# A change to a kernel

A Trainium2 kernel in raw Bass. Each change is traced through the code before it is run; then its result is given, and at the end why.

## The reference

~~~python
import numpy as np
import jax
import jax.numpy as jnp
def _softmax(x, axis=-1):
    return jax.nn.softmax(x, axis=axis)
def _gelu(x):
    return jax.nn.gelu(x, approximate=True)
def _silu(x):
    return jax.nn.silu(x)
def _sigmoid(x):
    return jax.nn.sigmoid(x)
def _layernorm(x, axis=-1, eps=1e-05):
    m = jnp.mean(x, axis=axis, keepdims=True)
    v = jnp.var(x, axis=axis, keepdims=True)
    return (x - m) / jnp.sqrt(v + eps)
def _scatter_add(tgt, idx, src, axis=0):
    return tgt.at[idx].add(src)
def _segment_sum(src, seg, n):
    return jax.ops.segment_sum(src, seg, n)
kernel_name = 'mk_gnn_resnorm_d1_gnn_r32_a475a3'
def setup_inputs(seed: int=0):
    np.random.seed(seed)
    _w = jnp.asarray
    def _rec_inputs():
        import jax
        import jax.numpy as jnp
        _gk = jax.random.key(seed)
        x = -0.000202 + 1 * jax.random.normal(jax.random.fold_in(_gk, 1), (3125, 128), jnp.float32)
        _s = jax.random.randint(jax.random.fold_in(_gk, 2), (25000,), 0, 3125, jnp.int32)
        _d = jax.random.randint(jax.random.fold_in(_gk, 3), (25000,), 0, 3125, jnp.int32)
        _loop = jnp.arange(3125, dtype=jnp.int32)
        src = jnp.concatenate([_s, _d, _loop])
        dst = jnp.concatenate([_d, _s, _loop])
        _o = jnp.argsort(dst, stable=True)
        src = src[_o]
        dst = dst[_o]
        edge_attr_64 = 0.000189758 + 1.00013 * jax.random.normal(jax.random.fold_in(_gk, 11), (53125, 64), jnp.float32)
        return (x, src, dst, edge_attr_64)
    x, src, dst, edge_attr_64 = _rec_inputs()
    def _L0_gnn_setup():
        import jax, jax.numpy as jnp
        import numpy as np
        N_NODES = 50000
        N_EDGES = 25000
        IN_CH = 128
        HID = 128
        EDGE_DIM = 64
        N_LAYERS = 3
        BN_EPS = 1e-05
        LN_EPS = 1e-05
        def _layer_norm(x, g, b):
            mu = jnp.mean(x, axis=-1, keepdims=True)
            var = jnp.mean(jnp.square(x - mu), axis=-1, keepdims=True)
            return (x - mu) * jax.lax.rsqrt(var + LN_EPS) * g + b
        key = jax.random.key(seed)
        ks = jax.random.split(key, 16)
        s = 1.0 / np.sqrt(HID)
        inp = {'feature_vector': jax.random.normal(ks[0], (N_NODES, IN_CH), jnp.float32), 'adj_index': jax.random.randint(ks[1], (2, N_EDGES), 0, N_NODES, jnp.int64) if jax.config.jax_enable_x64 else jax.random.randint(ks[1], (2, N_EDGES), 0, N_NODES, jnp.int32), 'edge_vector': jax.random.normal(ks[2], (N_EDGES, EDGE_DIM), jnp.float32), 'eps': jnp.zeros((N_LAYERS,), jnp.float32), 'edge_W': jax.random.normal(ks[3], (N_LAYERS, EDGE_DIM, IN_CH), jnp.float32) * (1.0 / np.sqrt(EDGE_DIM)), 'edge_b': jnp.zeros((N_LAYERS, IN_CH), jnp.float32), 'W1': jax.random.normal(ks[4], (N_LAYERS, IN_CH, HID), jnp.float32) * s, 'b1': jnp.zeros((N_LAYERS, HID), jnp.float32), 'bn_g': jnp.ones((N_LAYERS, HID), jnp.float32), 'bn_b': jnp.zeros((N_LAYERS, HID), jnp.float32), 'bn_mean': jnp.zeros((N_LAYERS, HID), jnp.float32), 'bn_var': jnp.ones((N_LAYERS, HID), jnp.float32), 'W2': jax.random.normal(ks[5], (N_LAYERS, HID, HID), jnp.float32) * s, 'b2': jnp.zeros((N_LAYERS, HID), jnp.float32), 'ln_g': jnp.ones((HID,), jnp.float32), 'ln_b': jnp.zeros((HID,), jnp.float32)}
        return inp
    _L0_gnn_all = _L0_gnn_setup()
    _L0_gnn_in = {k: v for k, v in _L0_gnn_all.items() if k in ('eps', 'edge_W', 'edge_b', 'W1', 'b1', 'bn_g', 'bn_b', 'bn_mean', 'bn_var', 'W2', 'b2', 'ln_g', 'ln_b')}
    del _L0_gnn_all
    return {'x': x, 'src': src, 'dst': dst, 'edge_attr_64': edge_attr_64, 'L0_gnn_eps': _L0_gnn_in['eps'], 'L0_gnn_edge_W': _L0_gnn_in['edge_W'], 'L0_gnn_edge_b': _L0_gnn_in['edge_b'], 'L0_gnn_W1': _L0_gnn_in['W1'], 'L0_gnn_b1': _L0_gnn_in['b1'], 'L0_gnn_bn_g': _L0_gnn_in['bn_g'], 'L0_gnn_bn_b': _L0_gnn_in['bn_b'], 'L0_gnn_bn_mean': _L0_gnn_in['bn_mean'], 'L0_gnn_bn_var': _L0_gnn_in['bn_var'], 'L0_gnn_W2': _L0_gnn_in['W2'], 'L0_gnn_b2': _L0_gnn_in['b2'], 'L0_gnn_ln_g': _L0_gnn_in['ln_g'], 'L0_gnn_ln_b': _L0_gnn_in['ln_b']}
def reference(x, src, dst, edge_attr_64, L0_gnn_eps, L0_gnn_edge_W, L0_gnn_edge_b, L0_gnn_W1, L0_gnn_b1, L0_gnn_bn_g, L0_gnn_bn_b, L0_gnn_bn_mean, L0_gnn_bn_var, L0_gnn_W2, L0_gnn_b2, L0_gnn_ln_g, L0_gnn_ln_b):
    import jax
    import jax.numpy as jnp
    def _L0_gnn_ref(feature_vector, adj_index, edge_vector, eps, edge_W, edge_b, W1, b1, bn_g, bn_b, bn_mean, bn_var, W2, b2, ln_g, ln_b):
        import jax, jax.numpy as jnp
        import numpy as np
        N_NODES = 50000
        N_EDGES = 25000
        IN_CH = 128
        HID = 128
        EDGE_DIM = 64
        N_LAYERS = 3
        BN_EPS = 1e-05
        LN_EPS = 1e-05
        def _layer_norm(x, g, b):
            mu = jnp.mean(x, axis=-1, keepdims=True)
            var = jnp.mean(jnp.square(x - mu), axis=-1, keepdims=True)
            return (x - mu) * jax.lax.rsqrt(var + LN_EPS) * g + b
        src, dst = (adj_index[0], adj_index[1])
        n = feature_vector.shape[0]
        x = feature_vector
        for k in range(N_LAYERS):
            e = edge_vector @ edge_W[k] + edge_b[k]
            msg = jax.nn.relu(x[src] + e)
            agg = jax.ops.segment_sum(msg, dst, num_segments=n)
            z = (1.0 + eps[k]) * x + agg
            h = z @ W1[k] + b1[k]
            h = (h - bn_mean[k]) * jax.lax.rsqrt(bn_var[k] + BN_EPS) * bn_g[k] + bn_b[k]
            h = jax.nn.relu(h)
            x = h @ W2[k] + b2[k]
            x = jax.nn.relu(_layer_norm(x, ln_g, ln_b))
        return x
    edge_index = jnp.stack([src, dst])
    x = _layernorm(x + _L0_gnn_ref(x, edge_index, edge_attr_64, L0_gnn_eps, L0_gnn_edge_W, L0_gnn_edge_b, L0_gnn_W1, L0_gnn_b1, L0_gnn_bn_g, L0_gnn_bn_b, L0_gnn_bn_mean, L0_gnn_bn_var, L0_gnn_W2, L0_gnn_b2, L0_gnn_ln_g, L0_gnn_ln_b), axis=-1)
    return x
_drawn_inputs = setup_inputs
def setup_inputs(seed=0):
    import zlib
    import numpy as np
    out = dict(_drawn_inputs(seed))
    spreads = {'L0_gnn_eps': (0.0, 2.0),
     'L0_gnn_edge_b': (0.0, 0.1),
     'L0_gnn_b1': (0.0, 0.8),
     'L0_gnn_bn_g': (1.0, 0.2),
     'L0_gnn_bn_b': (0.0, 2.0),
     'L0_gnn_bn_mean': (0.0, 0.8),
     'L0_gnn_bn_var': (1.0, 0.2),
     'L0_gnn_b2': (0.0, 0.8),
     'L0_gnn_ln_g': (1.0, 0.2),
     'L0_gnn_ln_b': (0.0, 0.1)}
    factors = {}
    for name, (base, spread) in spreads.items():
        noise = np.random.default_rng([zlib.crc32(name.encode()), seed]).standard_normal(out[name].shape)
        drawn = base * np.exp(spread * noise) if base else spread * noise
        out[name] = jnp.asarray(drawn.astype(out[name].dtype))
    for name, factor in factors.items():
        out[name] = (out[name] * factor).astype(out[name].dtype)
    return out
~~~

## The kernel

This version passes the check below. Parts that the changes do not touch are left out, as marked.

~~~python
import concourse.bass as bass
from concourse import mybir
from contextlib import ExitStack
NODES, FEAT, EDGE_FEAT, LAYERS, EDGES = 3125, 128, 64, 3, 53125
EPS = 1e-5
P = 128
BANK_COLS = 512
QUAD = 4
BLOCK_QUADS = 4
BLOCK_TILES = QUAD * BLOCK_QUADS
BLOCK_EDGES = BLOCK_TILES * P
BODIES = -(-EDGES // (2 * BLOCK_EDGES))
BLOCKS = 2 * BODIES
EDGE_TILES = BLOCKS * BLOCK_TILES
EDGES_PAD = EDGE_TILES * P
QUADS = EDGE_TILES // QUAD
SORT_TILES = BODIES * BLOCK_TILES
LAYER_QUADS = BODIES * BLOCK_QUADS
NODE_TILE = -(-NODES // BLOCKS)
NODE_TILES = BLOCKS
NODES_PAD = NODE_TILES * NODE_TILE
SORT_WINDOW = 144
WINDOW = 64
# ... lines 24 to 27 left out
B2_PARTS = 3
VECS = 6
SLICES = 25
SLICE = NODES // SLICES
HALF = BLOCK_TILES // 2
FIRST = (0, 1, 2, 3, 5, 6, 8, 9, 11, 13, 14, 16, 17, 19, 21, 22)
SPAN = (3, 4, 4, 5, 4, 5, 5, 5, 5, 4, 5, 4, 5, 4, 3, 3)
SPANS = max(SPAN)
RUNS = (((0, 8), (0, 8), (0, 8), (1, 8), (3, 8)), ((8, 16), (8, 16), (8, 16), (8, 14), (8, 13)))
PAIRS = max(sum(b - a for a, b in runs) for runs in RUNS)
CHUNKS = ((0, 9), (9, 14), (14, SLICES))
CHUNK_OF_QUAD = (0, 1, 2, 2)
MIDDLE = 1562
SRT_COLS = LAYERS * FEAT + 2
HOT_COLS = QUAD * (SORT_WINDOW + WINDOW)
# ... lines 43 to 45 left out
C_MASK, C_FIRST, C_LOW, C_HIGH = 0, 256, 256 + SORT_TILES, 256 + SORT_TILES + SLICES
C_BASE, C_NODE = C_HIGH + SLICES, C_HIGH + SLICES + BODIES
C_COLS = C_NODE + SPANS
def node(l, t):
    return l * NODE_TILES + t + 1
def pair_at(t, k):
    runs = RUNS[t // HALF]
    return sum(b - a for a, b in runs[:k]) + t - runs[k][0]
def constants():
# ... lines 55 to 60 left out
        c[:, C_LOW + s] = held[0] * P
        c[:, C_HIGH + s] = (held[-1] + 1) * P
# ... lines 63 to 71 stand in the diff
        def sb(name, shape, dt=f32):
            return ctx.enter_context(nc.sbuf_tensor(name, shape, dt))
        def sem(name):
            return ctx.enter_context(nc.semaphore(name))
        def high(words, n):
            return words.bitcast(bf16)[:, 1:2 * n:2]
        def low(words, n):
            return words.bitcast(bf16)[:, 0:2 * n:2]
        xs = sb("xs", [P, NODE_TILES * FEAT])
# ... lines 81 to 99 left out
            return early_words[:, early[0] - n:early[0]].bitcast(dt) if dt != f32 else early_words[:, early[0] - n:early[0]]
        we = sb("we", [EDGE_FEAT, LAYERS, FEAT])
# ... lines 102 to 107 stand in the diff
        w2_all = sb("w2_all", [P, LAYERS, FEAT])
        b2_rows = first_use(2 * LAYERS * FEAT)[0:B2_PARTS, :].rearrange("p (l d) -> p l d", d=FEAT)
        b2_rest = first_use(2 * LAYERS * FEAT)[0:B2_PARTS, :].rearrange("p (l d) -> p l d", d=FEAT)
        b2_part = first_use(LAYERS * FEAT, bf16)[0:B2_PARTS, :].rearrange("p (l d) -> p l d", d=FEAT)
        b2_split = sb("b2_split", [B2_PARTS, 2 * LAYERS, FEAT], bf16)
        ones_b = sb("ones_b", [P, P], bf16)
# ... lines 114 to 129 left out
        tab = sb("tab", [P, C_COLS])
        src_i = sb("src_i", [P, EDGE_TILES], i32)
        dst_i = first_use(EDGE_TILES, i32)
        first_i = first_use(EDGE_TILES, i32)
        dst_f = sb("dst_f", [P, EDGE_TILES])
        first_f = first_use(EDGE_TILES)
# ... lines 136 to 142 stand in the diff
        misfits = sb("misfits", [P, 8])
        misfit = sb("misfit", [P, 1])
        ones = sb("ones", [P, 1])
        flag = sb("flag", [1, 1], i32)
# ... lines 147 to 154 left out
        relc = z_sum[:, 2 * SORT_TILES:2 * SORT_TILES + 2 * P]
# ... lines 156 to 168 stand in the diff
        attr_r = terms[:, 6:8, :]
        stage_p = terms[:, 0:6, :].rearrange("p (h k) e -> p h (k e)", h=2)
        one_s = xr[:, 0:SORT_TILES * SLICES // 2].bitcast(bf16).rearrange("p (c s) -> p c s", s=SLICES)
        less_s = region[:, 0:SORT_TILES * SLICES // 2].bitcast(bf16).rearrange("p (c s) -> p c s", s=SLICES)
# ... lines 173 to 176 left out
        ps = ctx.enter_context(nc.psum_tensor("ps", [P, 8 * BANK_COLS], f32))
        def bank(b, n=BANK_COLS):
            return ps[:, b * BANK_COLS:b * BANK_COLS + n]
# ... lines 180 to 193 left out
        xs_loaded = [sem(f"xs_loaded{n}") for n in range(len(CHUNKS))]
# ... lines 195 to 229 left out
        relB_loaded = [sem(f"relB_loaded{n}") for n in range(2)]
# ... lines 231 to 239 stand in the diff
        s_relu = sem("s_relu")
# ... lines 241 to 246 left out
        p_done = sem("p_done")
# ... lines 248 to 271 left out
        gg_taken = sem("gg_taken")
        g_msg = sem("g_msg")
        g_hot = sem("g_hot")
        g_used = sem("g_used")
        g_layer = sem("g_layer")
        g_step = sem("g_step")
        waits_passed = {name: sem(f"waits_passed_{name}") for name in ("sp", "pool", "act", "dve", "pe")}
        block = ctx.enter_context(nc.Block())
        def wait_alone(eng, name, semaphore, value):
            eng.wait_ge(semaphore, value)
            eng.sem_inc(waits_passed[name], 1)
# ... lines 283 to 299 left out
        def _(sp):
# ... lines 301 to 323 left out
            def store_hots(g):
                sp.wait_ge(hots_made, g + 1)
                sp.dma_start(hotrow[g * P:(g + 1) * P, :], hot_stage[:, :, :].rearrange("p q c -> p (q c)")
# ... lines 327 to 333 stand in the diff
            def load_terms(l, j, q):
# ... lines 335 to 340 left out
                if v >= 1:
                    sp.wait_ge(p_done, v * BLOCK_QUADS + q + 1)
                at = l * BLOCK_TILES * FEAT + q * QUAD * FEAT
                sp.dma_start(terms[:, BLOCK_QUADS + q, :], ep[j * P:(j + 1) * P, at:at + QUAD * FEAT]
# ... lines 345 to 350 stand in the diff
                for j in range(BODIES):
# ... lines 352 to 361 left out
                for n in range(2):
                    sp.wait_ge(ep_stored[n], 16 * (LAYER_QUADS // 2 + 1))
# ... lines 364 to 366 left out
                sp.dma_start(relrow[0:P, :], relT[:, 0, :]).then_inc(rel_stored, 16)
                sp.dma_start(relrow[P:SORT_TILES, :], relT[0:SORT_TILES - P, 1, :]).then_inc(rel_stored, 16)
# ... lines 369 to 377 stand in the diff
                            sp.wait_ge(table_ready, 16 * NODE_TILES * l)
                            sp.wait_ge(g_filled, l * LAYER_QUADS + BLOCK_QUADS)
                            for n in range(len(CHUNKS)):
                                load_slices(sp, tables[l - 1], n)
# ... lines 382 to 388 stand in the diff
                sp.dma_start(x_in, x[0:NODES_PAD, :].rearrange("(t p) d -> p t d", p=NT)).then_inc(xin_loaded, 16)
                for slot in range(BLOCK_QUADS):
                    sp.wait_ge(attr_loaded[slot], 32)
                with sp.Fori(0, LAYERS) as l:
                    with sp.Fori(0, BLOCKS) as b:
                        for k in range(BLOCK_QUADS):
                            wait_alone(sp, "sp", gg_taken, l * QUADS + b * BLOCK_QUADS + (k + 1))
# ... lines 396 to 406 left out
        def _(pool):
# ... lines 408 to 461 left out
        def _(act):
# ... lines 463 to 478 left out
            def second_part(n):
                for kind in range(2):
                    slot = 2 * kind + n % 2
# ... lines 482 to 512 left out
            def hidden(l, t, h, upto):
                wait_alone(act, "act", h_ready, node(l, upto))
                nc.scalar.activation(hT[:, h, :], zh_cols(h, 1), ACT.Relu, scale=bn_scale[:, bass.ds(l, 1)],
                                     bias=bn_bias[:, bass.ds(l, 1)]).then_inc(hT_ready, 1)
            def deviation(l, t, h, upto):
                act.wait_ge(var_ready, node(l, t))
                nc.scalar.activation(std[:, h:h + 1], mean_var[:, h, 1:2], ACT.Sqrt,
                                     bias=eps_col[0:NT, :]).then_inc(std_ready, 1)
# ... lines 521 to 527 left out
            def body(l, j, nodes, last=False):
                a, b = (j * 2 - 4, 0), (j * 2 - 3, 1)
                if nodes:
                    scaled(l, *a, b[0])
                    scaled(l, *b, b[0])
                relus(l, j, 1)
                relus(l, j, 2)
                if nodes:
                    hidden(l, *a, b[0])
                    hidden(l, *b, b[0])
                relus(l, j, 3)
                if nodes:
                    deviation(l, *a, b[0])
                    deviation(l, *b, b[0])
                if not last:
                    relus(l, j + 1, 0)
                if nodes:
                    features(l, *a, b[0])
                    features(l, *b, b[0])
# ... lines 547 to 568 left out
            with act.Else():
                act.wait_ge(pos_ready, 1)
                with act.Fori(0, LAYERS) as l:
# ... lines 572 to 578 left out
                    step = l * 6
# ... lines 580 to 601 left out
            for g, ts in enumerate(groups()):
                act.wait_ge(last_var, g + 1)
                nc.scalar.activation(std[:, ts], mean_var[:, ts, 1], ACT.Sqrt, bias=eps_col[0:NT, :]).then_inc(last_std, 1)
        @block.vector
        def _(dve):
            done = [0]
            def step(ins):
                done[0] += 1
                ins.then_inc(dve_step, 1)
                dve.wait_ge(dve_step, done[0])
# ... lines 612 to 614 left out
            nc.vector.memset(b2_split[:, :, :], 0.0)
# ... lines 616 to 622 stand in the diff
            sources = meta_u[:, :, 0]
            nc.vector.tensor_copy(part_f[:, :], part_i[:, :])
            nc.vector.tensor_copy(iota_f[:, :], iota_i[:, :])
            step(nc.vector.tensor_copy(sources.rearrange("p (j t) -> p j t", t=BLOCK_TILES), even_blocks(src_i[:, :])))
# ... lines 627 to 632 left out
            nc.vector.tensor_tensor(one_s, iota_f[:, 0:SLICES].unsqueeze(1).to_broadcast(all_slices),
                                    bucket[:, :].unsqueeze(2).to_broadcast(all_slices), ALU.is_equal).then_inc(one_ready, 1)
# ... lines 635 to 648 left out
            def same(a, b):
                n = b - a
                shape = [P, n, BLOCK_TILES, BLOCK_TILES]
# ... lines 652 to 660 left out
            def places(a, b):
# ... lines 662 to 667 left out
                columns = slice(a * BLOCK_TILES, b * BLOCK_TILES)
# ... lines 669 to 686 left out
            nc.vector.tensor_reduce(misfit[:, :], misfits[:, :], AX.X, ALU.add).then_inc(misfit_ready, 1)
            step(nc.vector.tensor_tensor(starts[:, :, :], bank(0, BODIES * SLICES).rearrange("p (g s) -> p g s", s=SLICES),
                                         tab[:, C_BASE:C_BASE + BODIES].unsqueeze(2).to_broadcast([P, BODIES, SLICES]),
                                         ALU.add))
            dve.wait_ge(misfit_sum, 1)
            nc.vector.tensor_copy(flag[:, :], ps[0:1, 2 * BANK_COLS:2 * BANK_COLS + 1]).then_inc(flag_ready, 1)
            places(*RANK_GROUPS[0])
# ... lines 694 to 700 stand in the diff
            step(nc.vector.tensor_tensor(bn_scale[:, :], bn_tmp[:, :], vec[:, :, 1], ALU.mult))
            step(nc.vector.tensor_tensor(bn_tmp[:, :], vec[:, :, 0], vec[:, :, 3], ALU.subtract))
            step(nc.vector.tensor_tensor(bn_bias[:, :], bn_tmp[:, :], bn_scale[:, :], ALU.mult))
            step(nc.vector.tensor_tensor(bn_bias[:, :], bn_bias[:, :], vec[:, :, 2], ALU.add))
            step(nc.vector.tensor_scalar(eps1[:, :], vec[:, :, 5], 1.0, None, ALU.add))
            for n in range(B2_PARTS):
                left = b2_rows if n == 0 else b2_rest
                step(nc.vector.tensor_copy(b2_part[:, :, :], left[:, :, :]))
                step(nc.vector.scalar_tensor_tensor(b2_split[:, :, :], b2_part[:, :, :], ident[0:B2_PARTS, n:n + 1],
                                                    b2_split[:, :, :], ALU.mult, ALU.add))
                step(nc.vector.tensor_tensor(b2_rest[:, :, :], left[:, :, :], b2_part[:, :, :], ALU.subtract))
            width = LAYERS * FEAT
# ... lines 713 to 719 stand in the diff
                for kind in range(2):
                    slot, m = 2 * kind + n % 2, 2 * n + kind
                    whole, left = attr_t[:, slot, :], attr_r[:, kind, :]
                    dve.wait_ge(attr_loaded[slot], (n // 2 + 1) * 32)
# ... lines 724 to 729 left out
            def staged(n):
                shape = [P, QUAD, LAYERS, FEAT]
# ... lines 732 to 738 left out
            def hots_of(g):
# ... lines 740 to 742 left out
                for at, window, relative in (
# ... lines 744 to 746 left out
                    shape = [P, BLOCK_QUADS, QUAD, window]
                    ins = nc.vector.tensor_tensor(
                        hot_stage[:, :, at:at + QUAD * window].rearrange("p q (t w) -> p q t w", w=window),
                        iota_f[:, 0:window].unsqueeze(1).unsqueeze(1).to_broadcast(shape),
                        relative.rearrange("p (q t) -> p q t", t=QUAD).unsqueeze(3).to_broadcast(shape), ALU.is_equal)
                ins.then_inc(hots_made, 1)
            def split_x(l):
# ... lines 754 to 761 stand in the diff
                def last_part(n):
                    dve.wait_ge(x_rest, l * len(CHUNKS) + (n + 1))
                    c, width = columns(n)
# ... lines 765 to 782 stand in the diff
                dve.wait_ge(es_loaded[q], (l * BODIES + (j + 1)) * 16)
                dve.wait_ge(g_filled, quad(l, j, q) + (BLOCK_QUADS + 1))
                nc.vector.tensor_tensor(terms[:, q, :], bank(q), terms[:, q, :], ALU.add).then_inc(s_added, 1)
            def add_p(l, j, q):
# ... lines 787 to 789 left out
                nc.vector.tensor_tensor(mine, rows[:, q, :], mine, ALU.add).then_inc(p_added, 1)
# ... lines 791 to 815 left out
            def node_sum(l, t, h, upto, tail=False):
                dve.wait_ge(flushed, l * BLOCKS + (min(t + 2, BLOCKS) if tail else t + 2) + 2)
                dve.wait_ge(xT_ready, node(l, upto))
                nc.vector.tensor_tensor(zT[:, h, :], zh_cols(h, 0), z_sum[:, bass.ds((t + 1) * NT, NT)],
                                        ALU.add).then_inc(z_ready, 1)
# ... lines 821 to 825 left out
            def node_norm(l, t, h, upto):
# ... lines 827 to 830 left out
                                               ALU.subtract, ALU.mult).then_inc(rstd_ready, 1)
# ... lines 832 to 838 stand in the diff
                    if q < BLOCK_QUADS - 1:
                        add_s(l, j, q + 1)
                        add_p(l, j, q + 1)
                    elif not last:
                        add_s(l, j + 1, 0)
                        add_p(l, j + 1, 0)
                turn(0)
                if flushes:
                    flush(l, j - 1, 0, first=flushes == "first")
                    flush(l, j - 1, 1)
                turn(1)
# ... lines 850 to 864 stand in the diff
            with dve.If(general == 0):
                split_attr(0)
                for n in range(LAYER_QUADS):
# ... lines 868 to 876 left out
                    hots_of(g)
# ... lines 878 to 894 stand in the diff
                        for h in range(2):
                            node_sum(l, t + h, h, t + 1, tail=True)
# ... lines 897 to 902 stand in the diff
                        for k in range(BLOCK_QUADS):
                            q = l * QUADS + b * BLOCK_QUADS + k
                            dve.wait_ge(gg_filled, q + 1)
                            dve.wait_ge(gg_rows[k], (l * BLOCKS + (b + 1)) * (16 * QUAD))
                            nc.vector.tensor_tensor(g_pre[:, k % 2, :], bank(7), rows[:, k, :],
                                                    ALU.add).then_inc(gg_taken, 1)
                            for j in range(QUAD):
                                for g in range(GROUPS):
                                    dve.wait_ge(g_used, (q * QUAD + j) * GROUPS + (g + 1))
                                    nc.vector.tensor_scalar(
                                        onehot_all, iota_f[:, 0:GROUP_COLS], float(g * GROUP_COLS),
                                        dst_f[:, bass.ds(b * BLOCK_TILES + (k * QUAD + j), 1)],
                                        ALU.add, ALU.is_equal).then_inc(g_hot, 1)
# ... lines 916 to 928 left out
                    for g, ts in enumerate(groups()):
                        for t in range(ts.start, ts.stop):
                            c = g * BANK_COLS + (t - ts.start) * FEAT
                            ins = nc.vector.scalar_tensor_tensor(
# ... lines 933 to 937 left out
                    for t in range(NODE_TILES):
                        ins = nc.vector.scalar_tensor_tensor(
# ... lines 940 to 969 left out
        def _(pe):
# ... lines 971 to 983 left out
            nc.tensor.matmul(ps[0:1, 2 * BANK_COLS:2 * BANK_COLS + 1], misfit[:, :], ones[:, :], start=True,
# ... lines 985 to 1003 stand in the diff
                    slot = 2 * kind + q % 2
                    pe.wait_ge(attr_mid, n * 2 + (kind + 1))
# ... lines 1006 to 1017 stand in the diff
                        at = pair_at(t, k) * P
                        for part in range(3):
                            ins = nc.tensor.matmul(bank(q)[:, c:c + FEAT], hot_g[0:SLICE, t // HALF, at:at + P],
                                                   x_part(part, FIRST[t] + k), start=k == 0 and part == 0,
                                                   stop=k == SPAN[t] - 1 and part == 2, skip_group_check=True)
                ins.then_inc(g_filled, 1)
            def clear(l, b, cols):
                pe.wait_ge(flushed, l * BLOCKS + (b + 1))
                nc.tensor.matmul(z_bank(cols), ones_b[0:1, :], zeros_b[:, :],
                                 start=True, stop=False, skip_group_check=True)
            def scatter_s(l, j, q, col):
                whole, left = terms[:, q, :], rest_s[:, q % 2, :]
                pe.wait_ge(hots_loaded[q], (l * BODIES + (j + 1)) * 16)
                pe.wait_ge(s_parts, l * LAYER_QUADS + j * BLOCK_QUADS + (q + 1))
                for t in range(QUAD):
                    for part in (high(whole, QUAD * FEAT), high(left, QUAD * FEAT), low(whole, QUAD * FEAT)):
# ... lines 1034 to 1046 stand in the diff
            def transposed(l, t, h, upto):
                pe.wait_ge(x_eps_ready, node(l, t))
                nc.tensor.matmul(zh_cols(h, 0), x_eps[:, h, :], ident[0:NT, 0:NT],
                                 start=True, stop=True, skip_group_check=True).then_inc(xT_ready, 1)
            def hidden(l, t, h, upto):
                pe.wait_ge(w1_ready, l + 1)
                pe.wait_ge(z_ready, node(l, upto))
                nc.tensor.matmul(zh_cols(h, 1), w1_cur[:, :], zT[:, h, :],
                                 start=True, stop=True, skip_group_check=True).then_inc(h_ready, 1)
            def output(l, t, h, upto):
                wait_alone(pe, "pe", hT_ready, node(l, upto))
                nc.tensor.matmul(y_cols(h), ones_b[0:B2_PARTS, 0:NT], one(b2_split, l), start=True, stop=False,
                                 skip_group_check=True)
                nc.tensor.matmul(y_cols(h), hT[:, h, :], one(w2_all, l),
# ... lines 1061 to 1095 stand in the diff
                        staged(j, q)
                pe.wait_ge(es_taken, LAYER_QUADS + 1)
                pe.wait_ge(ep_taken, LAYER_QUADS + 1)
                pe.wait_ge(relc_ready, 1)
                nc.tensor.matmul(bank(0, P), relc[:, 0:P], ident[:, :], start=True, stop=True, skip_group_check=True)
                nc.tensor.matmul(bank(1, P), relc[:, P:2 * P], ident[:, :], start=True, stop=True,
                                 skip_group_check=True).then_inc(relT_filled, 1)
# ... lines 1103 to 1115 left out
            with pe.Else():
                with pe.Fori(0, LAYERS) as l:
# ... lines 1118 to 1123 left out
                    with pe.Fori(0, BLOCKS) as b:
                        for k in range(BLOCK_QUADS):
# ... lines 1126 to 1137 left out
                            for j in range(QUAD):
                                for g in range(GROUPS):
                                    pe.wait_ge(g_hot, (q * QUAD + j) * GROUPS + (g + 1))
                                    nc.tensor.matmul(bank(g, GROUP_COLS), g_msgs[:, k % 2, j * FEAT:(j + 1) * FEAT],
                                                     onehot_all, start=False, stop=False,
                                                     skip_group_check=True).then_inc(g_used, 1)
# ... lines 1144 to 1164 left out
def kernel(**inputs):
# ... lines 1166 to 1176 left out
    dst = pad(inputs["dst"], EDGES_PAD, NODES).reshape(EDGE_TILES, P)
    src = pad(inputs["src"], EDGES_PAD).reshape(EDGE_TILES, P)
    first = dst[:, 0].reshape(BODIES, 2, BLOCK_TILES).copy()
    first[:, 0, :] = first[:, 0, 0:1]
    first[:, 1, :] = np.repeat(first[:, 1, ::QUAD], QUAD, axis=1)
    first = first.reshape(-1)
    attr = pad(inputs["edge_attr_64"], EDGES_PAD)
    eps = np.broadcast_to(np.asarray(inputs["L0_gnn_eps"])[:, None], (LAYERS, FEAT))
    columns = [inputs["L0_gnn_" + k] for k in ("b1", "bn_g", "bn_b", "bn_mean", "bn_var")] + [eps]
# ... lines 1186 to 1202 left out
    nc = bacc.Bacc("TRN2", target_bir_lowering=False, num_devices=1)
# ... lines 1204 to 1215 stand in the diff
~~~

## The check

Each version is built for the chip and then run in the instruction-level simulator with its race detector on. The run must end, and the outputs must be finite and agree with the reference within bounds. A version can fail by a data race, a semaphore race, a deadlock, NaN or inf, wrong values, a read of memory that it has not written, or a refusal by the build. The simulator fills memory that was never written with NaN and refuses most reads of bytes that still belong to an earlier tile.

## Change 1, to the kernel above

~~~diff
--- before.py
+++ after.py
@@ -63,9 +63,9 @@
     c[:, C_BASE:C_BASE + BODIES] = np.arange(BODIES) * BLOCK_EDGES
     c[:, C_NODE:C_NODE + SPANS] = SLICES * np.arange(P)[:, None] + np.arange(SPANS) - MIDDLE
     return c
-def build(nc, x, attr, src, dst, dst_first, tabs, edge_w, edge_b, vecs, w1, w2, b2, ln_g, ln_b, tables, srt, ep, relrow, hotrow, out):
+def build(nc, x, attr, src, dst, dst_first, tabs, edge_w, edge_b, vecs, w1, w2, b2, ln_g, ln_b, tables, srt, ep, relrow, kept, hotrow, out):
     f32, i32 = mybir.dt.float32, mybir.dt.int32
-    bf16, f16 = mybir.dt.bfloat16, mybir.dt.float16
+    bf16, f16, f8 = mybir.dt.bfloat16, mybir.dt.float16, mybir.dt.float8e4
     ALU, ACT, AX = mybir.AluOpType, mybir.ActivationFunctionType, mybir.AxisListType
     NT = NODE_TILE
     with ExitStack() as ctx:
@@ -102,6 +102,7 @@
         wf = sb("wf", [P, LAYERS * FEAT])
         wr = sb("wr", [P, LAYERS * FEAT])
         wx = sb("wx", [P, LAYERS * FEAT])
+        wz = sb("wz", [P, LAYERS * FEAT], bf16)
         eb_all = sb("eb_all", [P, LAYERS, FEAT])
         w1_all = sb("w1_all", [P, LAYERS, FEAT])
         w1_cur = sb("w1_cur", [P, FEAT])
@@ -136,7 +137,7 @@
         dst_rel = sb("dst_rel", [P, EDGE_TILES])
         base_i = first_use(QUADS, i32)
         col_f = sb("col_f", [P, QUADS])
-        col_i = sb("col_i", [P, BLOCKS, BLOCK_QUADS + 1], i32)
+        col_i = sb("col_i", [P, BODIES, BLOCK_QUADS + 1], i32)
         bank_i = first_use(BLOCKS * (BLOCK_QUADS + 1), i32).rearrange("p (b k) -> p b k", b=BLOCKS)
         bank_f = first_use(BLOCKS * (BLOCK_QUADS + 1)).rearrange("p (b k) -> p b k", b=BLOCKS)
         ends = sb("ends", [P, 8])
@@ -156,13 +157,13 @@
         relT = sb("relT", [P, 2, P], f16)
         rows = sb("rows", [P, BLOCK_QUADS, QUAD * FEAT])
         terms = sb("terms", [P, 2 * BLOCK_QUADS, QUAD * FEAT])
-        region = sb("region", [P, PAIRS * P + 4 * QUAD * FEAT])
+        region = sb("region", [P, BLOCK_QUADS * QUAD * SRT_COLS])
         relB = sb("relB", [P, 2, HALF * P], f16)
         hots = sb("hots", [P, BLOCK_QUADS, HOT_COLS], bf16)
         hot_stage = sb("hot_stage", [P, BLOCK_QUADS, HOT_COLS], bf16)
         stage_s = region[:, 0:BLOCK_QUADS * QUAD * SRT_COLS].rearrange("p (q t c) -> p q t c", q=BLOCK_QUADS, t=QUAD)
-        hot_words = 2 * PAIRS * P // 2
-        hot_g = region[:, 0:hot_words].bitcast(bf16).rearrange("p (h e) -> p h e", h=2)
+        hot_words = 2 * PAIRS * P // 4
+        hot_g = region[:, 0:hot_words].bitcast(f8).rearrange("p (h e) -> p h e", h=2)
         rests = region[:, hot_words:hot_words + 4 * QUAD * FEAT].rearrange("p (h e) -> p h e", h=4)
         rest_s, rest_p = rests[:, 0:2, :], rests[:, 2:4, :]
         attr_t = rows
@@ -231,9 +232,11 @@
         es_loaded = [sem(f"es_loaded{n}") for n in range(BLOCK_QUADS)]
         epl_loaded = [sem(f"epl_loaded{n}") for n in range(BLOCK_QUADS)]
         gathered = [sem(f"gathered{n}") for n in range(BLOCK_QUADS)]
+        x_biased = sem("x_biased")
         x_rest = sem("x_rest")
         x_split = sem("x_split")
-        hot_built = [sem(f"hot_built{n}") for n in range(2)]
+        hot_here = [sem(f"hot_here{n}") for n in range(2)]
+        hot_kept = [sem(f"hot_kept{n}") for n in range(2)]
         g_filled = sem("g_filled")
         s_added = sem("s_added")
         p_added = sem("p_added")
@@ -327,7 +330,7 @@
                              ).then_inc(hots_stored, 16)
             def load_rel(v, h):
                 if v >= 1:
-                    sp.wait_ge(hot_built[h], v)
+                    sp.wait_ge(hot_here[h], 16 * v)
                 at = (v % BODIES) * BLOCK_TILES + h * HALF
                 sp.dma_start(relB[0:SLICE, h, :], relrow[at:at + HALF, :].rearrange("t e -> (t e)").unsqueeze(0)
                              .to_broadcast([SLICE, HALF * P])).then_inc(relB_loaded[h], 16)
@@ -345,6 +348,15 @@
                              ).then_inc(epl_loaded[q], 16)
                 sp.dma_start(hots[:, q, :], hotrow[j * P:(j + 1) * P, q * HOT_COLS:(q + 1) * HOT_COLS]
                              ).then_inc(hots_loaded[q], 16)
+            def keep_hots(j, h):
+                sp.wait_ge(hot_here[h], 16 * (j + 1))
+                sp.dma_start(kept[(2 * j + h) * SLICE:(2 * j + h + 1) * SLICE, :], hot_g[0:SLICE, h, :]
+                             ).then_inc(hot_kept[h], 16)
+            def load_hots(l, j, h):
+                v = l * BODIES + j
+                sp.wait_ge(g_filled, (v - 1) * BLOCK_QUADS + 2 * (h + 1) + BLOCK_QUADS)
+                sp.dma_start(hot_g[0:SLICE, h, :], kept[(2 * j + h) * SLICE:(2 * j + h + 1) * SLICE, :]
+                             ).then_inc(hot_here[h], 16)
             sp.wait_ge(flag_ready, 1)
             general = sp.value_load(flag[0:1, 0:1])
             with sp.If(general == 0):
@@ -369,9 +381,16 @@
                 sp.wait_ge(rel_stored, 32)
                 for l in range(LAYERS):
                     for j in range(BODIES):
-                        for h in range(2):
-                            load_rel(l * BODIES + j, h)
                         for q in range(BLOCK_QUADS):
+                            if l == 0 and q % 2 == 0:
+                                load_rel(j, q // 2)
+                                if j >= 1:
+                                    keep_hots(j - 1, q // 2)
+                            elif q % 2 == 0:
+                                if l == 1 and j == 0:
+                                    keep_hots(BODIES - 1, q // 2)
+                                    sp.wait_ge(hot_kept[q // 2], 16 * (BODIES + 1))
+                                load_hots(l, j, q // 2)
                             if l or j:
                                 load_terms(l, j, q)
                         if j == 0 and l >= 1:
@@ -382,7 +401,7 @@
                 sp.wait_ge(g_filled, LAYERS * LAYER_QUADS + BLOCK_QUADS)
                 sp.dma_start(x_in, x[0:NODES_PAD, :].rearrange("(t p) d -> p t d", p=NT)).then_inc(xin_loaded, 16)
                 for h in range(2):
-                    sp.wait_ge(relB_loaded[h], 16 * LAYERS * BODIES)
+                    sp.wait_ge(relB_loaded[h], 16 * BODIES)
             with sp.Else():
                 for n in range(len(CHUNKS)):
                     sp.wait_ge(xs_loaded[n], 16)
@@ -616,7 +635,7 @@
             step(nc.vector.memset(ones_b[:, :], 1.0))
             for semaphore, value in ((flushed, 2), (es_taken, 1), (ep_taken, 1), (ep_stored[0], 16), (ep_stored[1], 16),
                                      (g_filled, BLOCK_QUADS), (s_added, BLOCK_QUADS), (s_done, BLOCK_QUADS),
-                                     (p_done, BLOCK_QUADS), (gg_taken, BLOCK_QUADS), (g_used, 1)):
+                                     (p_done, BLOCK_QUADS), (hot_kept[0], 16), (hot_kept[1], 16), (gg_taken, BLOCK_QUADS), (g_used, 1)):
                 dve.sem_inc(semaphore, value)
             dve.wait_ge(edges_loaded, 64)
             dve.wait_ge(iota_made, 5)
@@ -694,7 +713,9 @@
             step(nc.vector.tensor_copy(bank_f[:, :, :], bank_i[:, :, :]))
             step(nc.vector.tensor_tensor(bank_f[:, :, 0:BLOCK_QUADS], bank_f[:, :, 0:BLOCK_QUADS],
                                          col_f[:, :].rearrange("p (b k) -> p b k", k=BLOCK_QUADS), ALU.add))
-            step(nc.vector.tensor_copy(col_i[:, :, :], bank_f[:, :, :]))
+            by_body = bank_f[:, :, :].rearrange("p (j two) k -> p j two k", two=2)
+            nc.vector.tensor_copy(col_i[:, :, 0:1], by_body[:, :, 0, 0:1])
+            step(nc.vector.tensor_copy(col_i[:, :, 1:], by_body[:, :, 1, 0:BLOCK_QUADS]))
             dve.wait_ge(weights_loaded, 16 * 9)
             dve.wait_ge(bn_std_ready, 1)
             step(nc.vector.reciprocal(bn_tmp[:, :], bn_std[:, :]))
@@ -713,7 +734,9 @@
             step(nc.vector.tensor_tensor(wr[:, :], wf[:, :], high(wf[:, :], width), ALU.subtract))
             nc.vector.tensor_copy(wx[0:EDGE_FEAT, :], wf[0:EDGE_FEAT, :])
             step(nc.vector.tensor_copy(wx[EDGE_FEAT:P, :], wr[EDGE_FEAT:P, :]))
+            nc.vector.memset(wz[:, :], 0.0)
             step(nc.vector.tensor_tensor(low(wf[:, :], width), wr[:, :], high(wr[:, :], width), ALU.subtract))
+            step(nc.vector.tensor_copy(wz[0:EDGE_FEAT, :], low(wf[0:EDGE_FEAT, :], width)))
             dve.sem_inc(tables_ready, 1)
             general = dve.value_load(flag[0:1, 0:1])
             def split_attr(n):
@@ -754,8 +777,15 @@
                 def columns(n):
                     a, b = CHUNKS[n]
                     return slice(a * FEAT, b * FEAT), (b - a) * FEAT
+                def biased(n):
+                    dve.wait_ge(xs_loaded[n], (l + 1) * 16)
+                    c, width = columns(n)
+                    shape = [SLICE, width // FEAT, FEAT]
+                    blocks = xs[0:SLICE, c].rearrange("p (k d) -> p k d", d=FEAT)
+                    nc.vector.tensor_tensor(blocks, blocks, eb_all[0:SLICE, bass.ds(l, 1), :].to_broadcast(shape),
+                                            ALU.add).then_inc(x_biased, 1)
                 def remainder(n):
-                    dve.wait_ge(xs_loaded[n], (l + 1) * 16)
+                    dve.wait_ge(x_biased, l * len(CHUNKS) + (n + 1))
                     c, width = columns(n)
                     nc.vector.tensor_tensor(xr[0:SLICE, c], xs[0:SLICE, c], high(xs[0:SLICE, c], width),
                                             ALU.subtract).then_inc(x_rest, 1)
@@ -765,18 +795,19 @@
                     nc.vector.tensor_tensor(low(xs[0:SLICE, c], width), xr[0:SLICE, c], high(xr[0:SLICE, c], width),
                                             ALU.subtract).then_inc(x_split, 1)
                 for n in range(len(CHUNKS)):
+                    biased(n)
                     remainder(n)
                     last_part(n)
-            def build_hots(l, j, h):
-                v = l * BODIES + j
-                dve.wait_ge(relB_loaded[h], (v + 1) * 16)
-                dve.wait_ge(g_filled, v * BLOCK_QUADS + 2 * (h + 1))
+            def build_hots(j, h):
+                wait_alone(dve, "dve", relB_loaded[h], (j + 1) * 16)
+                wait_alone(dve, "dve", hot_kept[h], (j + 1) * 16)
+                wait_alone(dve, "dve", g_filled, j * BLOCK_QUADS + 2 * (h + 1))
                 for k, (a, b) in enumerate(RUNS[h]):
                     at = pair_at(a, k) * P
                     ins = nc.vector.tensor_scalar(
                         hot_g[0:SLICE, h, at:at + (b - a) * P], relB[0:SLICE, h, (a - h * HALF) * P:(b - h * HALF) * P],
-                        tab[0:SLICE, C_NODE + k:C_NODE + k + 1], None, ALU.is_equal)
-                ins.then_inc(hot_built[h], 1)
+                        tab[0:SLICE, C_NODE + k:C_NODE + k + 1], None, ALU.is_equal, saturate=False)
+                ins.then_inc(hot_here[h], 16)
             def quad(l, j, q):
                 return l * LAYER_QUADS + j * BLOCK_QUADS + q
             def add_s(l, j, q):
@@ -832,7 +863,7 @@
                 dve.wait_ge(rstd_ready, node(l, t) * 2)
                 nc.vector.scalar_tensor_tensor(norm[:, h, :], norm[:, h, :], rstd[:, h:h + 1], b_rows[0:NT, :],
                                                ALU.mult, ALU.add).then_inc(norm_ready, 1)
-            def body(l, j, flushes, nodes, last=False):
+            def body(l, j, flushes, nodes, builds, last=False):
                 a, b = (j * 2 - 4, 0), (j * 2 - 3, 1)
                 def turn(q):
                     parts(l, j, q)
@@ -850,15 +881,15 @@
                 if nodes:
                     node_sum(l, *a, b[0])
                     node_sum(l, *b, b[0])
-                if not last:
-                    build_hots(l, j + 1, 0)
+                if builds and not last:
+                    build_hots(j + 1, 0)
                 turn(2)
                 turn(3)
                 if nodes:
                     node_stats(l, *a, b[0])
                     node_stats(l, *b, b[0])
-                if not last:
-                    build_hots(l, j + 1, 1)
+                if builds and not last:
+                    build_hots(j + 1, 1)
                 if nodes:
                     node_norm(l, *a, b[0])
                     node_norm(l, *b, b[0])
@@ -878,17 +909,15 @@
                 nc.vector.memset(relc[:, SORT_TILES:2 * P], 0.0)
                 nc.vector.tensor_tensor(relc[:, 0:SORT_TILES], meta_s[:, :, 0], tab[:, C_FIRST:C_FIRST + SORT_TILES],
                                         ALU.subtract).then_inc(relc_ready, 1)
-                with dve.Fori(0, LAYERS) as l:
-                    build_hots(l, 0, 0)
-                    build_hots(l, 0, 1)
+                def layer(l, builds):
                     split_x(l)
                     add_s(l, 0, 0)
                     add_p(l, 0, 0)
-                    body(l, 0, False, False)
-                    body(l, 1, "first", False)
+                    body(l, 0, False, False, builds)
+                    body(l, 1, "first", False, builds)
                     with dve.Fori(2, BODIES - 1) as j:
-                        body(l, j, True, True)
-                    body(l, BODIES - 1, True, True, last=True)
+                        body(l, j, True, True, builds)
+                    body(l, BODIES - 1, True, True, builds, last=True)
                     flush(l, BODIES - 1, 0)
                     flush(l, BODIES - 1, 1)
                     for t in (NODE_TILES - 4, NODE_TILES - 2):
@@ -897,6 +926,11 @@
                         for stage in (node_stats, node_norm):
                             for h in range(2):
                                 stage(l, t + h, h, t + 1)
+                build_hots(0, 0)
+                build_hots(0, 1)
+                layer(0, True)
+                with dve.Fori(1, LAYERS) as l:
+                    layer(l, False)
             with dve.Else():
                 with dve.Fori(0, LAYERS) as l:
                     with dve.Fori(0, BLOCKS) as b:
@@ -985,19 +1019,14 @@
                              stop=True).then_inc(misfit_sum, 1)
             pe.wait_ge(tables_ready, 1)
             general = pe.value_load(flag[0:1, 0:1])
-            def terms_of(slot, t, cols, bias):
+            def terms_of(slot, t, cols):
                 cut, n = slice(t * P, (t + 1) * P), LAYERS * FEAT
                 firsts, thirds = high(attr_t[:, slot, :], QUAD * P)[:, cut], low(attr_t[:, slot, :], QUAD * P)[:, cut]
                 nc.tensor.matmul(cols, firsts, high(wf[:, :], n), start=True, stop=False, skip_group_check=True)
                 nc.tensor.matmul(cols, firsts, high(wr[:, :], n), start=False, stop=False, skip_group_check=True)
                 nc.tensor.matmul(cols, firsts, low(wf[:, :], n), start=False, stop=False, skip_group_check=True)
                 nc.tensor.matmul(cols, thirds, high(wx[:, :], n), start=False, stop=False, skip_group_check=True)
-                if bias:
-                    nc.tensor.matmul(cols, ones_b[0:B2_PARTS, :],
-                                     b2_split[:, LAYERS:2 * LAYERS, :].rearrange("p l d -> p (l d)"),
-                                     start=False, stop=False, skip_group_check=True)
-                return nc.tensor.matmul(cols, thirds[0:EDGE_FEAT, :], low(wf[0:EDGE_FEAT, :], n),
-                                        start=False, stop=True, skip_group_check=True)
+                return nc.tensor.matmul(cols, thirds, wz[:, :], start=False, stop=True, skip_group_check=True)
             def staged(j, q):
                 n = j * BLOCK_QUADS + q
                 for kind, (taken, filled) in enumerate(((es_taken, es_filled), (ep_taken, ep_filled))):
@@ -1006,12 +1035,12 @@
                     pe.wait_ge(attr_low, n * 2 + (kind + 1))
                     pe.wait_ge(taken, n + 1)
                     for t in range(QUAD):
-                        ins = terms_of(slot, t, bank(kind * BLOCK_QUADS + t, LAYERS * FEAT), kind == 0)
+                        ins = terms_of(slot, t, bank(kind * BLOCK_QUADS + t, LAYERS * FEAT))
                     ins.then_inc(filled, 1)
             def gather(l, j, q):
-                pe.wait_ge(hot_built[q // 2], l * BODIES + (j + 1))
-                pe.wait_ge(x_split, l * len(CHUNKS) + (CHUNK_OF_QUAD[q] + 1))
-                pe.wait_ge(s_added, l * LAYER_QUADS + j * BLOCK_QUADS + (q + 1))
+                wait_alone(pe, "pe", hot_here[q // 2], (l * BODIES + (j + 1)) * 16)
+                wait_alone(pe, "pe", x_split, l * len(CHUNKS) + (CHUNK_OF_QUAD[q] + 1))
+                wait_alone(pe, "pe", s_added, l * LAYER_QUADS + j * BLOCK_QUADS + (q + 1))
                 for t in range(q * QUAD, (q + 1) * QUAD):
                     c = (t % QUAD) * FEAT
                     for k in range(SPAN[t]):
@@ -1034,13 +1063,13 @@
                         ins = nc.tensor.matmul(ps[:, bass.ds(col, SORT_WINDOW)], part[:, t * FEAT:(t + 1) * FEAT],
                                                hots[:, q, t * SORT_WINDOW:(t + 1) * SORT_WINDOW], start=False, stop=False, skip_group_check=True)
                 ins.then_inc(s_done, 1)
-            def scatter_p(l, j, q, cols):
+            def scatter_p(l, j, q, col):
                 pe.wait_ge(p_parts, l * LAYER_QUADS + j * BLOCK_QUADS + (q + 1))
                 whole, left = terms[:, BLOCK_QUADS + q, :], rest_p[:, q % 2, :]
                 for t in range(QUAD):
                     for part in (high(whole, QUAD * FEAT), high(left, QUAD * FEAT), low(whole, QUAD * FEAT)):
                         at = QUAD * SORT_WINDOW + t * WINDOW
-                        ins = nc.tensor.matmul(ps[:, bass.ds(cols[q], WINDOW)], part[:, t * FEAT:(t + 1) * FEAT],
+                        ins = nc.tensor.matmul(ps[:, bass.ds(col, WINDOW)], part[:, t * FEAT:(t + 1) * FEAT],
                                                hots[:, q, at:at + WINDOW], start=False, stop=False,
                                                skip_group_check=True)
                 ins.then_inc(p_done, 1)
@@ -1061,35 +1090,37 @@
                                  start=False, stop=True, skip_group_check=True).then_inc(y_ready, 1)
             def body(l, j, nodes, last=False):
                 a, b = (j * 2 - 4, 0), (j * 2 - 3, 1)
-                _, cols = nc.values_load_multi_w_load_instructions(
-                    col_i[0:1, bass.ds(j * 2, 2), :].rearrange("p b k -> p (b k)"), engines=[mybir.EngineType.PE],
-                    min_val=0, max_val=(BLOCK_QUADS + 2) * BANK_COLS - SORT_WINDOW)
-                col, cols = cols[0], cols[BLOCK_QUADS + 1:2 * BLOCK_QUADS + 1]
+                def column(k):
+                    return nc.values_load_multi_w_load_instructions(
+                        col_i[0:1, bass.ds(j, 1), k:k + 1].rearrange("p b k -> p (b k)"),
+                        engines=[mybir.EngineType.PE], min_val=0,
+                        max_val=(BLOCK_QUADS + 2) * BANK_COLS - (WINDOW if k else SORT_WINDOW))[1][0]
                 if nodes:
                     transposed(l, *a, b[0])
                     transposed(l, *b, b[0])
                 gather(l, j, 2)
                 clear(l, j * 2, 0)
+                col = column(0)
                 scatter_s(l, j, 0, col)
                 clear(l, j * 2 + 1, 1)
-                scatter_p(l, j, 0, cols)
+                scatter_p(l, j, 0, column(1))
                 gather(l, j, 3)
                 if nodes:
                     hidden(l, *a, b[0])
                     hidden(l, *b, b[0])
                 scatter_s(l, j, 1, col)
-                scatter_p(l, j, 1, cols)
+                scatter_p(l, j, 1, column(2))
                 if not last:
                     gather(l, j + 1, 0)
                 if nodes:
                     output(l, *a, b[0])
                     output(l, *b, b[0])
                 scatter_s(l, j, 2, col)
-                scatter_p(l, j, 2, cols)
+                scatter_p(l, j, 2, column(3))
                 if not last:
                     gather(l, j + 1, 1)
                 scatter_s(l, j, 3, col)
-                scatter_p(l, j, 3, cols)
+                scatter_p(l, j, 3, column(4))
             with pe.If(general == 0):
                 with pe.Fori(0, BODIES) as j:
                     for q in range(BLOCK_QUADS):
@@ -1204,12 +1235,13 @@
     args = [nc.dram_tensor(k, v.shape, mybir.dt.from_np(v.dtype), kind="ExternalInput").ap() for k, v in arrays.items()]
     tables = [nc.dram_tensor(f"table{n}_dram", (NODES_PAD, FEAT), mybir.dt.float32, kind="Internal").ap()
               for n in range(LAYERS - 1)]
-    srt, ep, relrow, hotrow = [nc.dram_tensor(name, shape, dt, kind="Internal").ap() for name, shape, dt in (
+    srt, ep, relrow, kept, hotrow = [nc.dram_tensor(name, shape, dt, kind="Internal").ap() for name, shape, dt in (
         ("srt_dram", (BODIES * BLOCK_EDGES, SRT_COLS), mybir.dt.float32),
         ("ep_dram", (BODIES * P, LAYERS * BLOCK_TILES * FEAT), mybir.dt.float32),
         ("relrow_dram", (SORT_TILES, P), mybir.dt.float16),
+        ("kept_dram", (2 * BODIES * SLICE, PAIRS * P), mybir.dt.float8e4),
         ("hotrow_dram", (BODIES * P, BLOCK_QUADS * HOT_COLS), mybir.dt.bfloat16))]
     out = nc.dram_tensor("out_dram", (NODES_PAD, FEAT), mybir.dt.float32, kind="ExternalOutput").ap()
-    build(nc, *args, tables, srt, ep, relrow, hotrow, out)
+    build(nc, *args, tables, srt, ep, relrow, kept, hotrow, out)
     result = run_bass_kernel_spmd(nc, [arrays], core_ids=[0])
     return result.results[0]["out_dram"][:NODES]
~~~

### Trace

**Step 1, the hunks in order.**
- `build` takes `kept`; `f8` is float8e4.
- `wz` is a new bf16 [128, 384] buffer.
- `col_i` shrinks from 26 to 13 rows of 5.
- `region` becomes 16\*386 words, and `hot_g` becomes fp8, so `rests` moves down.
- Semaphores: `x_biased` is added, and `hot_built` becomes `hot_here` and `hot_kept`.
- SP: `load_rel` waits on `hot_here`; `keep_hots` and `load_hots` are added; the loop is reordered; the closing `relB_loaded` wait drops to 16\*BODIES.
- DVE: seeds for `hot_kept`, a two-part `col_i` fill, a `wz` fill, `biased`, `build_hots` only in layer 0, and layer 0 peeled.
- PE: the bias matmul goes, `wz` is used at K=128, `gather` waits change, and columns are loaded one at a time.
- DRAM: `kept` is (2\*13\*125, 4608) fp8.

**Step 2, sizes.** EDGES 53125 / 4096 gives BODIES = 13 and SORT_TILES = 208. RUNS sums are 8+8+8+7+5 = 36 and 8+8+8+6+5 = 35, so PAIRS = 36. Old `region` was 4608+2048 = 6656 words and the new one is 6176. `hot_words` = 2304, so `rests` ends at 4352. `stage_s` needs exactly 6176 and `less_s` needs 2600. All fit. SBUF falls by 1920 and 260 bytes and grows by 768, a net decrease.

**Step 3, columns.** The old PE code used `cols[0]` (block 2j, entry 0) and `cols[5:9]` (block 2j+1, entries 0 to 3). The new fill puts `by_body[:, :, 0, 0:1]` in entry 0 and `by_body[:, :, 1, 0:BLOCK_QUADS]` in entries 1 to 4. `scatter_p` for q uses `column(q + 1)`, the same value. The first copy has no step of its own, but the second writes other columns and later steps precede `tables_ready`. Any use of `col_i` in omitted lines cannot be seen.

**Step 4, wz.** Can the K=128 matmul add anything? Rows 64 to 127 of `wz` are zero by the memset, and `thirds` at those rows was already read in full with `wx`, hence written. Rows 0 to 63 are `low(wf)`, copied after the step that writes it. The memset precedes that stepped instruction on the in-order DVE, so the wait separates memset and copy. `tables_ready` follows. The sum is unchanged apart from the bias.

**Step 5, the bias.** Kind 0 loses its edge bias; `biased` adds `eb_all` at layer l to each chunk of `xs`. Every S edge gathers one row by one-hot, so x + bias arrives once. Does anything else read `xs` as plain x in this path? `last_part` already overwrote `low(xs)` with a third part, so `xs` was not a usable x afterwards. Kind 1 never had the matmul bias, so its source of bias is unchanged. `remainder` waits for `x_biased` = 3l+n+1: 1, 2, 3 in layer 0, and 7 to 9 in layer 2, matching one increment per chunk. The load of `eb_all` is in omitted lines; `weights_loaded` at 16\*9 is waited for before this point.

**Step 6, layer 0 hots.** `hot_kept` is seeded with 16 and `g_filled` with 4.
- `build_hots(0,0)` needs `relB_loaded` 16, kept 16 and `g_filled` 2, all reachable.
- `build_hots(1,0)` needs kept 32, which is `keep_hots(0,0)`, and `g_filled` 6, which is gather (0,1). So both the DMA reader and the PE reader are finished before the overwrite.
- `build_hots(12,1)` needs kept 208 and `g_filled` 52 = seed 4 + 48, gather (11,3).

Each keep waits for `hot_here` 16(j+1), and the next build waits for that keep, so only one DMA per semaphore is in flight. This respects the Trainium skill's DMA page, which warns of two DMAs sharing a semaphore.

**Step 7, possible cycle in layer 0.** DVE in body j-1 blocks on `build_hots(j,0)`, needing SP to issue `keep_hots(j-1,0)`. SP reaches it after `load_terms(j-1,3)`, which needs P scatter (j-2,3), already fed by DVE body j-2. `build_hots(j,1)` needs SP past `load_terms(j,1)`, hence P scatter (j-1,1). PE issues that after gather (j-1,3), whose hots were built one body before, and DVE's `parts` for q=1 came in `turn(1)`. `turn(3)` needs gather (j,0), whose hots came from `build_hots(j,0)`. No cycle closes.

**Step 8, layers 1 and 2.** At v=13, `keep_hots(12,h)` waits for 208, then SP waits for `hot_kept` 224 = seed 16 + 13\*16: every keep has landed before DRAM is read. `load_hots(1,0,0)` waits for `g_filled` 48+2+4 = 54: seed 4, 48 for twelve bodies, 2 for gathers (12,0) and (12,1). Gather waits for `hot_here` 14\*16 = 224. For v=38, h=1 the wait is 148+4+4 = 156, the count after gather (37,3). The following load waits on a gather that already waited on this one, so again one is in flight. The DVE increments reach 208 before SP starts the DMA increments, so sources do not mix.

At j=0 the keeps, loads and term loads depend only on the previous layer; slices then load, and `load_hots(1,1,0)` needs gather (1,0,1), which comes after them. No deadlock. `relB_loaded` ends at 208, matching the new closing wait.

**Step 9, fp8 operands.** The one-hot values 0 and 1 are exact in fp8. The stationary operand is fp8 and the moving one bf16, neither fp32. The DVE writes SBUF, where byte elements may start anywhere. The DMAs are fp8 to fp8, so HWDGE needs no cast. Shapes are [125, 4608] on both sides.

**Step 10, the padding pair.** Half 1 builds only 35 pairs, but `keep_hots` copies 36. Bytes 9088 to 9216 are words 2272 to 2304. Are they written? They lie inside `stage_s` row 5 (words 1930 to 2316), columns 342 to 374, staged edge terms; its stores precede this phase. They are not unwritten. As fp8 they are arbitrary and may decode to NaN, but no matmul reads pair 35 of half 1: its last tile ends at pair 34. The residue is a DMA copying meaningless bytes, which matters only if a copy's source is tested for finiteness.

**Step 11, peeled layer.** `layer(0, True)` passes a Python 0 to `bass.ds(l, 1)` and to the wait sums; layers 1 and 2 use `Fori(1, LAYERS)`. Counts continue from l\*BODIES, and the node and flush waits keep their formulas. PE still loops all three layers with matching counts.

**Step 12, weighing.** No certain fault was found. The riskiest new access is the DMA rewrite of `hot_g`, closed by the `g_filled` wait in `load_hots`. The remaining doubt is the padding pair's bytes and the omitted uses of `col_i`. The forecast is a pass.

Verdict before the run: it passes the check (chance of passing: 72 in 100).

### Result

The version produced NaN or inf.

~~~text
NonfiniteError: region has 617 nan elements, 0.10711805555555555%
~~~

## Trying a fix

Step 10 found it. 617 elements at 0.107118 % means 576000 in all, which is 125 x 4608: one `hot_g[0:SLICE, h, :]` copy for half 1, padding pair included. A repair that limits `keep_hots` to the pairs built must limit `load_hots` too, since DRAM padding would otherwise be read unwritten.

~~~diff
--- before.py
+++ after.py
@@ -349,12 +349,14 @@
                 sp.dma_start(hots[:, q, :], hotrow[j * P:(j + 1) * P, q * HOT_COLS:(q + 1) * HOT_COLS]
                              ).then_inc(hots_loaded[q], 16)
+            def built(h):
+                return sum(b - a for a, b in RUNS[h]) * P
             def keep_hots(j, h):
                 sp.wait_ge(hot_here[h], 16 * (j + 1))
-                sp.dma_start(kept[(2 * j + h) * SLICE:(2 * j + h + 1) * SLICE, :], hot_g[0:SLICE, h, :]
+                sp.dma_start(kept[(2 * j + h) * SLICE:(2 * j + h + 1) * SLICE, 0:built(h)], hot_g[0:SLICE, h, 0:built(h)]
                              ).then_inc(hot_kept[h], 16)
             def load_hots(l, j, h):
                 v = l * BODIES + j
                 sp.wait_ge(g_filled, (v - 1) * BLOCK_QUADS + 2 * (h + 1) + BLOCK_QUADS)
-                sp.dma_start(hot_g[0:SLICE, h, :], kept[(2 * j + h) * SLICE:(2 * j + h + 1) * SLICE, :]
+                sp.dma_start(hot_g[0:SLICE, h, 0:built(h)], kept[(2 * j + h) * SLICE:(2 * j + h + 1) * SLICE, 0:built(h)]
                              ).then_inc(hot_here[h], 16)
             sp.wait_ge(flag_ready, 1)
~~~

Half 0 still moves 36 pairs and half 1 now moves 35, exactly the columns that `build_hots` writes and the matmuls read, so neither copy meets stale or unwritten bytes. Shapes match on both sides, and semaphore counts and buffer sizes stay as they were. The run stopped at a copy, so a fault in layers 1 and 2, such as a race around `load_hots`, may still have been hidden; the traced counts speak against it. Chance of passing: 85 in 100.

The patched version passed the check.

The run confirms that the copies were at fault, and the check finds no second fault; the patched version was not run on a chip. The patch only quiets the check: no matmul read pair 35 of half 1. It gives up no overlap. The forecast's "exactly the columns that `build_hots` writes and the matmuls read" is half wrong: by `SPAN` the matmuls read 35 of 36 pairs in half 0 and 33 of 35 in half 1.

## Why change 1 failed

The deciding rule, that a DMA source must be finite in its own dtype, is inferred: the message names only `region` and a count, the count fits one copy of a half of `hot_g`, and the passing patch changes only those copies. Before the change no printed DMA read `hot_g`; the matmuls alone took it, up to `pair_at(12, 4)` = 34 in half 1.

Only the checker objects. Both sides have one dtype, so by the Trainium skill's DMA page nothing casts, and the stray bytes reach no matmul.

The trace in hindsight. Step 10 found the right bytes and named the condition on which they matter, a finiteness test of a copy's source. Step 12 went wrong in the weighing: it forecast a pass, in effect assuming that a finite-value test looks only at results that are used. Two printed things spoke against that. The check's failure list names NaN or inf as such, beside its demand that the outputs be finite. The new dtype `f8` turns one float32 word into four byte patterns, so over 16000 leftover bytes some NaN codes were nearly sure.

Step 2 computed 36 and 35 but drew only PAIRS = 36 from them, leaving the mismatch to step 10.

The recounted semaphore values hold: 54, 156, 208 and 224 agree with the code, and so do the word offsets. The patched version keeps the `g_filled` waits and the `col_i` layout, which step 12 had singled out as the riskiest access and as a remaining doubt.

To carry over. When a buffer padded to the larger of two halves is copied whole by a DMA, compare the copied extent with what each half's writer fills. Leftover words viewed in a narrower float type can be NaN to this checker even if no compute reads them.
